# A change to a kernel

A Trainium2 kernel in Tile. Each change is traced through the code before it is run; then its result is given, and at the end why.

## The reference

~~~python
import numpy as np
import jax
import jax.numpy as jnp
def _softmax(x, axis=-1):
    return jax.nn.softmax(x, axis=axis)
def _gelu(x):
    return jax.nn.gelu(x, approximate=True)
def _silu(x):
    return jax.nn.silu(x)
def _sigmoid(x):
    return jax.nn.sigmoid(x)
def _layernorm(x, axis=-1, eps=1e-05):
    m = jnp.mean(x, axis=axis, keepdims=True)
    v = jnp.var(x, axis=axis, keepdims=True)
    return (x - m) / jnp.sqrt(v + eps)
def _scatter_add(tgt, idx, src, axis=0):
    return tgt.at[idx].add(src)
def _segment_sum(src, seg, n):
    return jax.ops.segment_sum(src, seg, n)
kernel_name = 'mk_adaln_ffn_d1_seqx_r4_e85548'
def setup_inputs(seed: int=0):
    np.random.seed(seed)
    _w = jnp.asarray
    def _rec_inputs():
        import jax
        import jax.numpy as jnp
        _rk = jax.random.key(seed)
        x = 7.971e-05 + 1 * jax.random.normal(jax.random.fold_in(_rk, 1), (16, 256, 256), jnp.float32)
        _lenS = 256 - jax.random.randint(jax.random.fold_in(_rk, 7), (16,), 0, max(1, 256 // 4) + 1, jnp.int32)
        _lenS2 = 256 - jax.random.randint(jax.random.fold_in(_rk, 8), (16,), 0, max(1, 256 // 4) + 1, jnp.int32)
        itok_B_0_6 = jax.random.randint(jax.random.fold_in(_rk, 11), (16,), 0, 7, jnp.int32)
        return (x, itok_B_0_6)
    x, itok_B_0_6 = _rec_inputs()
    def _L0_cond_setup():
        import jax, jax.numpy as jnp
        import numpy as np
        N_PROFILES = 8
        HIDDEN = 256
        BOTTLENECK = 128
        EPS = 1e-05
        key = jax.random.key(seed)
        ks = jax.random.split(key, 8)
        B, S, H, K, P = (16, 512, HIDDEN, BOTTLENECK, N_PROFILES)
        down_w = jax.random.normal(ks[0], (P, H, K), dtype=jnp.float32) * (1.0 / np.sqrt(H))
        down_b = jax.random.normal(ks[1], (P, K), dtype=jnp.float32) * 0.01
        up_w = jax.random.normal(ks[2], (P, K, H), dtype=jnp.float32) * (1.0 / np.sqrt(K))
        up_b = jax.random.normal(ks[3], (P, H), dtype=jnp.float32) * 0.01
        ln_g = jnp.ones((P, H), dtype=jnp.float32)
        ln_b = jnp.zeros((P, H), dtype=jnp.float32)
        hidden = jax.random.normal(ks[4], (B, S, H), dtype=jnp.float32)
        profile_ids = jax.random.randint(ks[5], (B,), 0, P)
        return {'hidden': hidden, 'profile_ids': profile_ids, 'down_w': down_w, 'down_b': down_b, 'up_w': up_w, 'up_b': up_b, 'ln_g': ln_g, 'ln_b': ln_b}
    _L0_cond_all = _L0_cond_setup()
    _L0_cond_in = {k: v for k, v in _L0_cond_all.items() if k in ('down_w', 'down_b', 'up_w', 'up_b', 'ln_g', 'ln_b')}
    del _L0_cond_all
    def _L0_ffn_setup():
        import jax, jax.numpy as jnp
        import numpy as np
        TOP_K = 2
        def _mlp(x, w1, b1, w2, b2):
            h = jax.nn.gelu(jnp.einsum('bsd,di->bsi', x, w1) + b1)
            return jnp.einsum('bsi,id->bsd', h, w2) + b2
        key = jax.random.key(seed)
        ks = jax.random.split(key, 8)
        B, S, D, I, E = (2, 512, 256, 1024, 8)
        s_in = 1.0 / np.sqrt(D)
        s_mid = 1.0 / np.sqrt(I)
        return {'x': jax.random.normal(ks[0], (B, S, D), jnp.float32), 'gate_w': jax.random.normal(ks[1], (D, E), jnp.float32) * s_in, 'gate_b': jnp.zeros((E,), jnp.float32), 'sh_w1': jax.random.normal(ks[2], (D, I), jnp.float32) * s_in, 'sh_b1': jnp.zeros((I,), jnp.float32), 'sh_w2': jax.random.normal(ks[3], (I, D), jnp.float32) * s_mid, 'sh_b2': jnp.zeros((D,), jnp.float32), 'ew1': jax.random.normal(ks[4], (E, D, I), jnp.float32) * s_in, 'eb1': jnp.zeros((E, I), jnp.float32), 'ew2': jax.random.normal(ks[5], (E, I, D), jnp.float32) * s_mid, 'eb2': jnp.zeros((E, D), jnp.float32)}
    _L0_ffn_all = _L0_ffn_setup()
    _L0_ffn_in = {k: v for k, v in _L0_ffn_all.items() if k in ('gate_w', 'gate_b', 'sh_w1', 'sh_b1', 'sh_w2', 'sh_b2', 'ew1', 'eb1', 'ew2', 'eb2')}
    del _L0_ffn_all
    return {'x': x, 'itok_B_0_6': itok_B_0_6, 'L0_cond_down_w': _L0_cond_in['down_w'], 'L0_cond_down_b': _L0_cond_in['down_b'], 'L0_cond_up_w': _L0_cond_in['up_w'], 'L0_cond_up_b': _L0_cond_in['up_b'], 'L0_cond_ln_g': _L0_cond_in['ln_g'], 'L0_cond_ln_b': _L0_cond_in['ln_b'], 'L0_ffn_gate_w': _L0_ffn_in['gate_w'], 'L0_ffn_gate_b': _L0_ffn_in['gate_b'], 'L0_ffn_sh_w1': _L0_ffn_in['sh_w1'], 'L0_ffn_sh_b1': _L0_ffn_in['sh_b1'], 'L0_ffn_sh_w2': _L0_ffn_in['sh_w2'], 'L0_ffn_sh_b2': _L0_ffn_in['sh_b2'], 'L0_ffn_ew1': _L0_ffn_in['ew1'], 'L0_ffn_eb1': _L0_ffn_in['eb1'], 'L0_ffn_ew2': _L0_ffn_in['ew2'], 'L0_ffn_eb2': _L0_ffn_in['eb2']}
def reference(x, itok_B_0_6, L0_cond_down_w, L0_cond_down_b, L0_cond_up_w, L0_cond_up_b, L0_cond_ln_g, L0_cond_ln_b, L0_ffn_gate_w, L0_ffn_gate_b, L0_ffn_sh_w1, L0_ffn_sh_b1, L0_ffn_sh_w2, L0_ffn_sh_b2, L0_ffn_ew1, L0_ffn_eb1, L0_ffn_ew2, L0_ffn_eb2):
    import jax
    import jax.numpy as jnp
    def _L0_cond_ref(hidden, profile_ids, down_w, down_b, up_w, up_b, ln_g, ln_b):
        import jax, jax.numpy as jnp
        import numpy as np
        N_PROFILES = 8
        HIDDEN = 256
        BOTTLENECK = 128
        EPS = 1e-05
        Wd = down_w[profile_ids]
        bd = down_b[profile_ids][:, None]
        Wu = up_w[profile_ids]
        bu = up_b[profile_ids][:, None]
        g = ln_g[profile_ids][:, None]
        b = ln_b[profile_ids][:, None]
        z = jax.nn.relu(jnp.einsum('bsh,bhk->bsk', hidden, Wd) + bd)
        y = hidden + jnp.einsum('bsk,bkh->bsh', z, Wu) + bu
        mu = jnp.mean(y, axis=-1, keepdims=True)
        var = jnp.mean(jnp.square(y - mu), axis=-1, keepdims=True)
        return (y - mu) * jax.lax.rsqrt(var + EPS) * g + b
    def _L0_ffn_ref(x, gate_w, gate_b, sh_w1, sh_b1, sh_w2, sh_b2, ew1, eb1, ew2, eb2):
        import jax, jax.numpy as jnp
        import numpy as np
        TOP_K = 2
        def _mlp(x, w1, b1, w2, b2):
            h = jax.nn.gelu(jnp.einsum('bsd,di->bsi', x, w1) + b1)
            return jnp.einsum('bsi,id->bsd', h, w2) + b2
        E = ew1.shape[0]
        router_probs = jax.nn.softmax(jnp.einsum('bsd,de->bse', x, gate_w) + gate_b, axis=-1)
        expert_values, expert_indices = jax.lax.top_k(router_probs, k=TOP_K)
        expert_values = expert_values / (jnp.sum(expert_values, axis=-1, keepdims=True) + 1e-09)
        h = jax.nn.gelu(jnp.einsum('bsd,edi->bsei', x, ew1) + eb1)
        all_outputs = jnp.einsum('bsei,eid->bsed', h, ew2) + eb2
        one_hot = jax.nn.one_hot(expert_indices, E, dtype=x.dtype)
        weights_E = (one_hot * expert_values[..., None]).sum(axis=2)
        moe_out = jnp.einsum('bse,bsed->bsd', weights_E, all_outputs)
        return x + _mlp(x, sh_w1, sh_b1, sh_w2, sh_b2) + moe_out
    x = x + _L0_ffn_ref(_L0_cond_ref(x, itok_B_0_6, L0_cond_down_w, L0_cond_down_b, L0_cond_up_w, L0_cond_up_b, L0_cond_ln_g, L0_cond_ln_b), L0_ffn_gate_w, L0_ffn_gate_b, L0_ffn_sh_w1, L0_ffn_sh_b1, L0_ffn_sh_w2, L0_ffn_sh_b2, L0_ffn_ew1, L0_ffn_eb1, L0_ffn_ew2, L0_ffn_eb2)
    return x
_drawn_inputs = setup_inputs
def setup_inputs(seed=0):
    import zlib
    import numpy as np
    out = dict(_drawn_inputs(seed))
    spreads = {'L0_cond_ln_g': (1.0, 0.2),
     'L0_cond_ln_b': (0.0, 0.1),
     'L0_ffn_gate_b': (0.0, 0.1),
     'L0_ffn_sh_b1': (0.0, 0.1),
     'L0_ffn_sh_b2': (0.0, 0.1),
     'L0_ffn_eb1': (0.0, 0.339),
     'L0_ffn_eb2': (0.0, 0.1)}
    factors = {'L0_cond_down_b': 3.595, 'L0_cond_up_b': 3.505}
    for name, (base, spread) in spreads.items():
        noise = np.random.default_rng([zlib.crc32(name.encode()), seed]).standard_normal(out[name].shape)
        drawn = base * np.exp(spread * noise) if base else spread * noise
        out[name] = jnp.asarray(drawn.astype(out[name].dtype))
    for name, factor in factors.items():
        out[name] = (out[name] * factor).astype(out[name].dtype)
    return out
~~~

## The kernel

This version passes the check below.

~~~python
from contextlib import ExitStack
import concourse.bass as bass
import concourse.tile as tile
from concourse import mybir
from concourse.bass import ds
from concourse.masks import make_identity
from concourse._compat import with_exitstack
F32 = mybir.dt.float32
F16 = mybir.dt.float16
BF16 = mybir.dt.bfloat16
I32 = mybir.dt.int32
AF = mybir.ActivationFunctionType
ALU = mybir.AluOpType
AX = mybir.AxisListType
PSUM = bass.MemoryType.PSUM
DRAM = bass.MemoryType.DRAM
P = 128
NB = 16
S = 256
D = 256
FF = 1024
E = 8
NT = NB * S
NTILE = NT // P
NC = FF // P
KC = D // P
BLK = 256
NBLK = (2 * NT + E * (BLK - 1)) // BLK
NDYN = NBLK - E
NV = E * NT + NDYN * BLK
NBUF = 3
GRPS = (4, 4, 4, 4, 4, 4, 4, 4)
G0 = tuple(sum(GRPS[:g]) for g in range(len(GRPS) + 1))
TG = 1024
P0_AT = 5
RATIO = 1.3
N_ACT = 8
N_TAB = 4
N_AHEAD = 24
ALT = (3, 5, 7)
MANUAL = ('SP',)
SCAT = 2
MID = ()
O_W1 = 0
O_W2 = 2 * KC * FF
WCOLS = O_W2 + 2 * NC * D
TAILF = 11 + D
EXP_MASK = 0x7F800000
S_BITS = float((127 + 14 + 127) << 23)
R_BITS = float(14 << 23)
LN_EPS = 1e-5
RSQRT_SEED = float(0x5F3759DF)
@with_exitstack
def adapter_moe_kernel(
    ctx: ExitStack,
    tc: tile.TileContext,
    x: bass.AP,
    xT: bass.AP,
    ids: bass.AP,
    adp: bass.AP,
    rows: bass.AP,
    lngb: bass.AP,
    gate_w: bass.AP,
    gate_b: bass.AP,
    ew: bass.AP,
    eb2: bass.AP,
    sb2: bass.AP,
    out: bass.AP,
):
    nc = tc.nc
    keep = ctx.enter_context(tc.tile_pool(name="keep", bufs=1))
    hp = ctx.enter_context(tc.tile_pool(name="hp", bufs=2))
    dp = ctx.enter_context(tc.tile_pool(name="dp", bufs=1, space=DRAM))
    ps_a = ctx.enter_context(tc.tile_pool(name="ps_a", bufs=3, space=PSUM))
    ps_y = ctx.enter_context(tc.tile_pool(name="ps_y", bufs=2, space=PSUM))
    ps_t = ctx.enter_context(tc.tile_pool(name="ps_t", bufs=3, space=PSUM))
    scr = dp.tile([E, P, WCOLS], F16, tag="scr", name="scr")
    scrt = dp.tile([E, P, TAILF], F32, tag="scrt", name="scrt")
    xrow = dp.tile([NT, 2 * D], F16, tag="xrow", name="xrow")
    idx = dp.tile([NV, 1], I32, tag="idx", name="idx")
    yrow = dp.tile([2 * NT + NV, D], F32, tag="yrow", name="yrow")
    def const(shape, dt, name):
        return keep.tile(shape, dt, tag=name, name=name)
    base = const([P, NTILE, D], F32, "base")
    xlnT = const([P, NB, 2, KC, S], F16, "xlnT")
    wsh = const([P, WCOLS], F16, "wsh")
    tsh = const([P, 11], F32, "tsh")
    L = const([P, NTILE, E], F32, "L")
    oh = const([P, 2, NTILE, E], F32, "oh")
    m1 = const([P, NTILE], F32, "m1")
    sli = const([P, 2, NTILE], I32, "sli")
    tst = [const([P, TAILF], F32, f"tst{i}") for i in range(NBUF)]
    ident = const([P, P], F16, "ident")
    make_identity(nc, ident)
    def pow2_scales(m, s_bits, r_bits):
        n = m.shape[1]
        e = hp.tile([P, n], I32, tag=f"p2e{n}", name=f"p2e{n}")
        nc.vector.tensor_scalar(m, m, 1e-18, None, ALU.max)
        nc.vector.tensor_scalar(e, m.bitcast(I32), EXP_MASK, None, ALU.bitwise_and)
        nc.vector.tensor_scalar(s_bits.bitcast(I32), e, -1.0, S_BITS, ALU.mult, ALU.add)
        nc.vector.tensor_scalar(r_bits.bitcast(I32), e, R_BITS, None, ALU.subtract)
    def allmax(dst, src):
        nc.gpsimd.partition_all_reduce(dst, src, P, bass.bass_isa.ReduceOp.max)
    ids_sb = const([1, NB], I32, "ids_sb")
    gw32 = const([P, KC, E], F32, "gw32")
    gb_t = const([P, 32], F32, "gb_t")
    sb2_b = const([P, D], F32, "sb2_b")
    gateb_b = const([P, E], F32, "gateb_b")
    amx0 = const([P, 3], F32, "amx0")
    amx = const([P, 3], F32, "amx")
    hbound = const([P, 1], F32, "hbound")
    mx = const([P, 2], F32, "mx")
    sx = const([P, 2], F32, "sx")
    rx = const([P, 2], F32, "rx")
    rlog = const([P, 1], F32, "rlog")
    gw = const([P, 2, KC, E], F16, "gw")
    def x_scales():
        nc.vector.tensor_reduce(amx0[:, 0:1], gb_t[:, 0:16], AX.X, ALU.max, apply_absolute_value=True)
        nc.vector.tensor_reduce(amx0[:, 1:2], gb_t[:, 16:32], AX.X, ALU.max, apply_absolute_value=True)
        nc.vector.tensor_reduce(amx0[:, 2:3], gw32, AX.XY, ALU.max, apply_absolute_value=True)
        allmax(amx, amx0)
        nc.vector.tensor_tensor(hbound, amx[:, 0:1], amx[:, 1:2], ALU.add)
        nc.vector.tensor_scalar(hbound, hbound, 256.0, None, ALU.mult)
        nc.vector.tensor_scalar(mx[:, 0:1], amx[:, 0:1], 16.0, amx[:, 1:2], ALU.mult, ALU.add)
        nc.vector.tensor_copy(mx[:, 1:2], amx[:, 2:3])
        pow2_scales(mx, sx, rx)
        nc.vector.tensor_tensor(rlog, rx[:, 0:1], rx[:, 1:2], ALU.mult)
        nc.vector.tensor_scalar(gw[:, 0], gw32, sx[:, 1:2], None, ALU.mult)
        nc.vector.scalar_tensor_tensor(
            gw[:, 1], gw32, sx[:, 1:2], gw[:, 0], ALU.mult, ALU.subtract
        )
    pooled = []
    def anchor(ins):
        pooled[:] = [getattr(ins, "ins", ins)]
    def rsqrt(pool, r, var, n):
        V = nc.vector
        t = pool.tile([P, n], F32, tag=f"rs_t{n}", name="rs_t")
        a = pool.tile([P, n], F32, tag=f"rs_a{n}", name="rs_a")
        V.tensor_scalar(a, var, LN_EPS, None, ALU.add)
        yield
        V.tensor_scalar(
            r.bitcast(I32), a.bitcast(I32), -0.5, RSQRT_SEED, ALU.mult, ALU.add
        )
        yield
        for _ in range(3):
            V.scalar_tensor_tensor(t, r, -0.5, r, ALU.mult, ALU.mult)
            yield
            V.tensor_tensor(t, t, a, ALU.mult)
            yield
            V.scalar_tensor_tensor(r, t, 1.5, r, ALU.add, ALU.mult)
            yield
    half = const([P, 2], F32, "half")
    nc.gpsimd.memset(half, 0.5)
    warm = const([P, 2], F32, "warm")
    def mlp_steps(xin, w, tail, evac, act_hi=False):
        hh = hp.tile([P, 2, NC, BLK], F16, tag="hh", name="hh")
        w1 = w[:, O_W1 : O_W1 + 2 * KC * FF].rearrange("p (l k f) -> p l k f", l=2, k=KC)
        w2 = w[:, O_W2 : O_W2 + 2 * NC * D].rearrange("p (l c d) -> p l c d", l=2, c=NC)
        st = {}
        def g1(c):
            if c % 4 == 0:
                st["h"] = hp.tile([P, 4, BLK], F32, tag="h32", name="h32")
            h32 = st["h"]
            pa = ps_a.tile([P, BLK], F32, tag="pa", name="pa")
            seq = [(wl, xl, k) for k in range(KC) for wl, xl in ((0, 0), (0, 1), (1, 0))]
            for i, (wl, xl, k) in enumerate(seq):
                nc.tensor.matmul(
                    pa,
                    w1[:, wl, k, c * P : (c + 1) * P],
                    xin[:, xl, k, :],
                    start=i == 0,
                    stop=i == len(seq) - 1,
                )
            nc.scalar.activation(
                h32[:, c % 4, :],
                pa,
                AF.Gelu_apprx_tanh,
                bias=tail[:, c : c + 1],
                scale=tail[:, 8:9],
            )
            if c % 4 == 3:
                hi = hh[:, 0, c - 3 : c + 1, :]
                if act_hi:
                    nc.scalar.activation(hi, h32, AF.Copy, scale=tail[:, 9:10])
                else:
                    nc.vector.tensor_scalar(hi, h32, tail[:, 9:10], None, ALU.mult)
                later.append(
                    lambda: nc.vector.scalar_tensor_tensor(
                        hh[:, 1, c - 3 : c + 1, :], h32, tail[:, 9:10], hi,
                        ALU.mult, ALU.subtract,
                    )
                )
        def g2(c):
            if c == 0:
                st["py"] = ps_y.tile([P, 2, D], F32, tag="py", name="py")
            py = st["py"]
            t = c // 4
            seq = [
                (hl, wl, k)
                for k in range((c % 4) * 2, (c % 4) * 2 + 2)
                for hl, wl in ((0, 0), (0, 1), (1, 0))
            ]
            for i, (hl, wl, k) in enumerate(seq):
                mm = nc.tensor.matmul(
                    py[:, t, :],
                    hh[:, hl, k, t * P : (t + 1) * P],
                    w2[:, wl, k, :],
                    start=c % 4 == 0 and i == 0,
                    stop=c % 4 == 3 and i == len(seq) - 1,
                )
                last_mm[:] = [getattr(mm, "ins", mm)]
            if c == 7:
                later.append(lambda: evac(py))
        return g1, g2
    pend = []
    last_mm = []
    later = []
    def settle(n):
        for f in later[:n]:
            f()
        del later[:n]
    def unit_steps(unit):
        g1, g2 = unit
        prev = pend.pop() if pend else None
        pend.append(g2)
        for c in range(NC):
            n = len(later)
            g1(c)
            settle(n)
            yield
            if prev is not None:
                n = len(later)
                prev(c)
                settle(n)
                if c == NC - 1:
                    settle(9)
                yield
    def run_unit(unit):
        for _ in unit_steps(unit):
            pass
    def flush():
        g2 = pend.pop()
        settle(9)
        for c in range(NC):
            g2(c)
        settle(9)
    def shared_unit(b, act_hi=False):
        def evac(py):
            dst = base[:, 2 * b : 2 * b + 2, :]
            nc.vector.scalar_tensor_tensor(dst, py, tsh[:, 10:11], dst, ALU.mult, ALU.add)
        return mlp_steps(xlnT[:, b], wsh, tsh, evac, act_hi)
    wst = []
    junk = [xlnT[:, NB - 2 : NB].rearrange("p b l k s -> p (b l k s)")]
    def alloc_wst(pool):
        i = len(wst)
        wst.append(pool.tile([P, WCOLS], F16, tag=f"wst{i}", name=f"wst{i}", bufs=1))
    def prep_half(e, h):
        n = 2056 - 8 * h
        if e in ALT:
            o = 2 * 1024 + h * 2 * 2056
            t = xlnT.rearrange("p b l k s -> p (b l k s)")[:, o : o + 2 * n].bitcast(F32)
        else:
            t = wp.tile([P, 2056], F32, tag="wf", name="wf", bufs=2)
        nc.sync.dma_start(t[:, 0:n], ew[e, :, h * 2056 : h * 2056 + n])
        return t
    def prep_load(e):
        return [prep_half(e, h) for h in range(2)]
    class Prep:
        def __init__(self, e, wf):
            self.e, self.wf = e, wf
            self.m0 = wp.tile([P, 3], F32, tag="m0", name="m0")
            self.m = wp.tile([P, 3], F32, tag="m", name="m")
            self.sc = wp.tile([P, 3], F32, tag="sc", name="sc")
            self.rc = wp.tile([P, 3], F32, tag="rc", name="rc")
            self.tl = wp.tile([P, 11], F32, tag="tl", name="tl")
        def square(self, h):
            o = 2 * h
            nc.scalar.activation(
                junk[0], self.wf[h][:, 0:2048], AF.Square, accum_out=self.m0[:, o : o + 1]
            )
        def bmax(self):
            nc.vector.tensor_reduce(
                self.m0[:, 1:2], self.wf[0][:, 2048:2056], AX.X, ALU.max,
                apply_absolute_value=True,
            )
        def root(self, h):
            m0, o = self.m0, 2 * h
            nc.gpsimd.tensor_tensor(m0[:, o : o + 1], m0[:, o : o + 1], half[:, 0:1], ALU.pow)
        def reduce(self, lo, hi):
            allmax(self.m[:, lo:hi], self.m0[:, lo:hi])
        def hscale(self):
            m = self.m
            nc.vector.tensor_scalar(m[:, 1:2], m[:, 0:1], hbound, m[:, 1:2], ALU.mult, ALU.add)
        def scales(self, lo, hi):
            pow2_scales(self.m[:, lo:hi], self.sc[:, lo:hi], self.rc[:, lo:hi])
        def tail1(self, tl):
            nc.vector.tensor_copy(tl[:, 0:8], self.wf[0][:, 2048:2056])
            nc.vector.tensor_tensor(tl[:, 8:9], rx[:, 0:1], self.rc[:, 0:1], ALU.mult)
            nc.vector.tensor_copy(tl[:, 9:10], self.sc[:, 1:2])
        def tail2(self, tl):
            rc = self.rc
            nc.vector.tensor_tensor(tl[:, 10:11], rc[:, 1:2], rc[:, 2:3], ALU.mult)
        def scale_steps(self):
            self.square(0)
            yield
            self.square(1)
            yield
            self.bmax()
            nc.gpsimd.tensor_tensor(
                self.m0[:, 0:3:2], self.m0[:, 0:3:2], half, ALU.pow
            )
            self.reduce(0, 3)
            yield
            self.hscale()
            self.scales(0, 3)
            self.tail1(self.tl)
            self.tail2(self.tl)
            yield
        def weights(self):
            return wsh if self.e == E else wst[self.e % NBUF]
        def hi(self, h):
            w, o = self.weights(), (O_W1, O_W2)[h]
            nc.scalar.activation(
                w[:, o : o + 2048], self.wf[h][:, 0:2048], AF.Copy,
                scale=self.sc[:, 2 * h : 2 * h + 1],
            )
        def lo(self, h):
            w, o = self.weights(), (O_W1, O_W2)[h]
            nc.vector.scalar_tensor_tensor(
                w[:, o + 2048 : o + 4096], self.wf[h][:, 0:2048],
                self.sc[:, 2 * h : 2 * h + 1], w[:, o : o + 2048], ALU.mult, ALU.subtract,
            )
        def split_steps(self):
            e, tail = self.e, tst[self.e % NBUF]
            nc.vector.tensor_copy(tail[:, 0:11], self.tl)
            nc.sync.dma_start(tail[:, 11 : 11 + D], eb2[e : e + 1, :].partition_broadcast(P))
            for h in range(2):
                self.hi(h)
                yield
                self.lo(h)
                yield
        def steps(self):
            yield from self.scale_steps()
            yield from self.split_steps()
    def run(steps):
        for _ in steps:
            pass
    def store_split(e):
        for o in (O_W1, O_W2):
            nc.sync.dma_start(scr[e, :, o : o + 4096], wst[e % NBUF][:, o : o + 4096])
        nc.sync.dma_start(scrt[e], tst[e % NBUF])
    def adapter_load(ap, b, early=None):
        xt = ap.tile([P, 2, D], F32, tag="xt", name="xt", bufs=6)
        nc.sync.dma_start(xt, x[b * S : (b + 1) * S, :].rearrange("(t p) d -> p t d", p=P))
        xTt = ap.tile([P, KC, S], F32, tag="xTt", name="xTt", bufs=4)
        nc.sync.dma_start(xTt, xT[b])
        if early is not None:
            early()
        pid = nc.sync.value_load(ids_sb[0:1, b : b + 1], min_val=0, max_val=7)
        wa = ap.tile([P, 513], F32, tag="wa", name="wa", bufs=4)
        nc.sync.dma_start(wa, adp[ds(pid, 1)].rearrange("o p f -> (o p) f"))
        rw = ap.tile([P, 3, D], F32, tag="rw", name="rw", bufs=6)
        nc.sync.dma_start(
            rw.rearrange("p r d -> p (r d)"), rows[ds(pid, 1), :].partition_broadcast(P)
        )
        return xt, xTt, wa, rw
    def adapter_x(ap, loaded):
        y, xTt, wa, rw = loaded
        anchor(nc.gpsimd.tensor_tensor(y, y, rw[:, 0:1, :].broadcast_to([P, 2, D]), ALU.add))
        return y, xTt, wa, rw
    def adapter_z(ap, loaded):
        y, xTt, wa, rw = loaded
        pz = ps_t.tile([P, S], F32, tag="pt", name="pz")
        for k in range(KC):
            nc.tensor.matmul(
                pz, wa[:, k * P : (k + 1) * P], xTt[:, k, :], start=k == 0, stop=k == KC - 1
            )
        zT = ap.tile([P, S], F32, tag="zT", name="zT")
        return zT, lambda: nc.scalar.activation(zT, pz, AF.Relu, bias=wa[:, 512:513])
    def adapter_up(loaded, zT):
        wa = loaded[2]
        py = ps_t.tile([P, 2, D], F32, tag="pt", name="pya")
        for t in range(2):
            nc.tensor.matmul(
                py[:, t, :], zT[:, t * P : (t + 1) * P], wa[:, 256:512], start=True, stop=True
            )
        return py
    def adapter_stats(ap, loads, pys):
        n = len(loads)
        st = ap.tile([P, 2 * n, 6], F32, tag=f"st{n}", name="st")
        mv = ap.tile([P, 2 * n, 2], F32, tag=f"mv{n}", name="mv")
        rstd = ap.tile([P, 2 * n], F32, tag=f"rstd{n}", name="rstd")
        for i in range(n):
            y = loads[i][0]
            nc.vector.tensor_tensor(y, pys[i], y, ALU.add)
            yield 600
            for t in range(2):
                nc.vector.bn_stats(st[:, 2 * i + t, :], y[:, t, :])
                yield 335
        for j in range(2 * n):
            nc.vector.bn_aggr(mv[:, j, :], st[:, j, :])
            yield
        yield from rsqrt(ap, rstd, mv[:, :, 1], 2 * n)
        for i in range(n):
            y, xTt, wa, rw = loads[i]
            yield (rw, y, mv[:, 2 * i : 2 * i + 2, :], rstd[:, 2 * i : 2 * i + 2])
    def adapter_ln(b, st):
        rw, y, mv, rstd = st
        xn = base[:, 2 * b : 2 * b + 2, :]
        for t in range(2):
            nc.vector.scalar_tensor_tensor(
                y[:, t, :], y[:, t, :], mv[:, t, 0:1], rw[:, 1, :], ALU.subtract, ALU.mult
            )
            yield 396
        for t in range(2):
            nc.vector.scalar_tensor_tensor(
                xn[:, t, :], y[:, t, :], rstd[:, t : t + 1], rw[:, 2, :], ALU.mult, ALU.add
            )
            yield 396
    def adapter_hi(ap, b):
        hl = ap.tile([P, 2, 2, D], F16, tag="hl", name="hl")
        xn = base[:, 2 * b : 2 * b + 2, :]
        nc.scalar.activation(hl[:, :, 0, :], xn, AF.Copy, scale=sx[:, 0:1])
        return hl
    def adapter_lo(b, hl):
        xn = base[:, 2 * b : 2 * b + 2, :]
        ins = nc.vector.scalar_tensor_tensor(
            hl[:, :, 1, :], xn, sx[:, 0:1], hl[:, :, 0, :], ALU.mult, ALU.subtract
        )
        nc.sync.dma_start(
            xrow[b * S : (b + 1) * S, :].rearrange("(t p) f -> p t f", p=P),
            hl.rearrange("p t l d -> p t (l d)"),
        )
        return getattr(ins, "ins", ins)
    def adapter_T(b, hl):
        pt = ps_t.tile([P, 2, KC, S], F16, tag="pt", name="ptx")
        for t in range(2):
            for l in range(2):
                for k in range(KC):
                    nc.tensor.transpose(
                        pt[:, l, k, t * P : (t + 1) * P],
                        hl[:, t, l, k * P : (k + 1) * P],
                        ident,
                    )
        return lambda: nc.scalar.activation(xlnT[:, b], pt, AF.Copy)
    def gate(b):
        pg = ps_t.tile([P, 2, E], F32, tag="pt", name="pg")
        for t in range(2):
            tok = slice(t * P, (t + 1) * P)
            seq = [(xl, wl, k) for k in range(KC) for xl, wl in ((0, 0), (0, 1), (1, 0))]
            for i, (xl, wl, k) in enumerate(seq):
                nc.tensor.matmul(
                    pg[:, t, :], xlnT[:, b, xl, k, tok], gw[:, wl, k, :],
                    start=i == 0, stop=i == len(seq) - 1,
                )
        return lambda: nc.vector.scalar_tensor_tensor(
            L[:, 2 * b : 2 * b + 2, :], pg, rlog,
            gateb_b.unsqueeze(1).broadcast_to([P, 2, E]), ALU.mult, ALU.add,
        )
    def iota_f(n, name, base=0, step=1, cm=0, dt=F32):
        ti = const([P, n], I32, name + "_i")
        nc.gpsimd.iota(ti, pattern=[[step, n]], base=base, channel_multiplier=cm)
        if dt is I32:
            return ti
        tf = const([P, n], dt, name)
        nc.vector.tensor_copy(tf, ti)
        return tf
    rev8 = iota_f(E, "rev8", base=E, step=-1)
    vbase = iota_f(E, "vbase", step=NT)
    iota128 = iota_f(P, "iota128", dt=F16)
    iota_p = iota_f(1, "iota_p", cm=1)
    tokid = iota_f(2 * NTILE, "tokid", step=P, cm=1, dt=I32)
    ltri = const([P, P], F16, "ltri")
    nc.vector.tensor_scalar(ltri, iota128, iota_p, None, ALU.is_gt)
    ones = const([P, P], F16, "ones")
    nc.vector.memset(ones, 1.0)
    mc = const([P, len(GRPS) + 1, E], F16, "mc")
    nc.vector.memset(mc[:, 0, :], 0.0)
    def route_top(rp, g):
        V = nc.vector
        j0, GRP = G0[g], GRPS[g]
        TJ = [P, GRP, E]
        js = slice(j0, j0 + GRP)
        rev_b = rev8.unsqueeze(1).broadcast_to(TJ)
        def rt(shape, dt, name):
            return rp.tile(shape, dt, tag=name, name=name)
        def first_max(src, m, o):
            i = rt([P, GRP], F32, "imax")
            t = rt(TJ, F32, "fm")
            V.tensor_reduce(m, src, AX.X, ALU.max)
            yield
            V.tensor_tensor(t, src, m.unsqueeze(2).broadcast_to(TJ), ALU.is_ge)
            yield
            V.tensor_tensor(t, t, rev_b, ALU.mult)
            yield
            V.tensor_reduce(i, t, AX.X, ALU.max)
            yield
            V.tensor_tensor(o, rev_b, i.unsqueeze(2).broadcast_to(TJ), ALU.is_equal)
            yield
        Lg = L[:, js, :]
        yield from first_max(Lg, m1[:, js], oh[:, 0, js, :])
        L2 = rt(TJ, F32, "L2")
        V.scalar_tensor_tensor(L2, oh[:, 0, js, :], -3.0e38, Lg, ALU.mult, ALU.add)
        yield
        m2 = rt([P, GRP], F32, "m2")
        yield from first_max(L2, m2, oh[:, 1, js, :])
        M = rt(TJ, F16, "M")
        V.tensor_tensor(M, oh[:, 0, js, :], oh[:, 1, js, :], ALU.add)
        yield
        ms = rt([P, E], F32, "ms")
        V.tensor_reduce(ms, M.rearrange("p j e -> p e j"), AX.X, ALU.add)
        yield
        V.tensor_tensor(mc[:, g + 1, :], mc[:, g, :], ms, ALU.add)
        yield
        yield M
    def route(rp, g):
        for v in route_top(rp, g):
            if v is not None:
                M = v
            yield None
        yield from route_slots(rp, g, M)
    def route_slots(rp, g, M):
        V = nc.vector
        j0, GRP = G0[g], GRPS[g]
        TJ = [P, GRP, E]
        js = slice(j0, j0 + GRP)
        def rt(shape, dt, name):
            return rp.tile(shape, dt, tag=name, name=name)
        pr = ps_t.tile(TJ, F32, tag="pt", name="pr")
        nc.tensor.matmul(pr, ltri, M, start=True, stop=False)
        for j in range(GRP - 1):
            n = GRP - 1 - j
            nc.tensor.matmul(
                pr[:, j + 1 :, :], ones, M[:, j : j + 1, :].broadcast_to([P, n, E]),
                start=False, stop=False,
            )
        nc.tensor.matmul(
            pr, ones, mc[:, g : g + 1, :].broadcast_to(TJ), start=False, stop=True
        )
        slot = rt(TJ, F32, "slot")
        V.tensor_tensor(slot, pr, vbase.unsqueeze(1).broadcast_to(TJ), ALU.add)
        yield
        t2 = rt([P, 2, GRP, E], F32, "t2")
        V.tensor_tensor(
            t2, oh[:, :, js, :], slot.unsqueeze(1).broadcast_to([P, 2, GRP, E]), ALU.mult
        )
        yield
        sl = rt([P, 2, GRP], F32, "sl")
        V.tensor_reduce(sl, t2, AX.X, ALU.add)
        yield
        V.tensor_copy(sli[:, :, js], sl)
        yield
        todo.extend((c, j) for j in range(j0, j0 + GRP) for c in range(2))
    todo = []
    def scatter_ids(n):
        for _ in range(min(n, len(todo))):
            c, j = todo.pop(0)
            with tc.issue_after(pooled[0]):
                ins = nc.gpsimd.indirect_dma_start(
                    out=idx[:, :],
                    out_offset=bass.IndirectOffsetOnAxis(ap=sli[:, c, j : j + 1], axis=0),
                    in_=tokid[:, c * NTILE + j : c * NTILE + j + 1],
                    in_offset=None,
                )
            apart("isc", ins)
    def apart(group, ins):
        ins = getattr(ins, "ins", ins)
        tc.declare_no_dep(ins, group=group, reason="rows of the scatters differ")
        tc.add_to_no_dep_group(group, ins)
    meta = const([P, 2, NDYN], I32, "meta")
    itab = const([P, 2, NBLK], I32, "itab")
    gtab = const([P, 2, NBLK], I32, "gtab")
    NTH = NT // BLK
    thr = iota_f(NTH, "thr", step=BLK)
    io8 = iota_f(E, "io8")
    ios = iota_f(NDYN, "ios")
    q1 = const([P, 1], F32, "q1")
    nc.vector.tensor_scalar(q1, iota_p, float(E), None, ALU.subtract)
    isdyn = const([P, 1], F32, "isdyn")
    nc.vector.tensor_scalar(isdyn, iota_p, float(E), None, ALU.is_ge)
    stat_row = const([P, 1], F32, "stat_row")
    nc.vector.tensor_scalar(stat_row, iota_p, float(E), float(NTH), ALU.is_lt, ALU.mult)
    nc.vector.tensor_tensor(stat_row, stat_row, iota_p, ALU.mult)
    vrow = const([P, E], F32, "vrow")
    nc.vector.tensor_scalar(vrow, vbase, 1.0 / BLK, 1.0, ALU.mult, ALU.add)
    ident32 = const([P, P], F32, "ident32")
    nc.vector.tensor_copy(ident32, ident)
    counted = []
    def block_table(rp, ahead):
        V = nc.vector
        def rt(shape, dt, name):
            return rp.tile(shape, dt, tag=name, name=name)
        pc = ps_t.tile([P, E], F32, tag="pt", name="pc")
        mm = nc.tensor.matmul(pc, ones, mc[:, len(GRPS), :], start=True, stop=True)
        counted.append(getattr(mm, "ins", mm))
        cnt = rt([P, E], F32, "cnt")
        V.tensor_copy(cnt, pc)
        c1 = rt([P, E, NTH], F32, "c1")
        V.tensor_tensor(
            c1,
            cnt.unsqueeze(2).broadcast_to([P, E, NTH]),
            thr.unsqueeze(1).broadcast_to([P, E, NTH]),
            ALU.is_gt,
        )
        nb = rt([P, E], F32, "nb")
        V.tensor_reduce(nb, c1[:, :, 1:], AX.X, ALU.add)
        ea = rt([P, E], F32, "ea")
        eb = rt([P, E], F32, "eb")
        V.tensor_copy(ea, nb)
        ends, dst = ea, eb
        for sh in (1, 2, 4):
            V.tensor_copy(dst[:, 0:sh], ends[:, 0:sh])
            V.tensor_tensor(dst[:, sh:], ends[:, sh:], ends[:, : E - sh], ALU.add)
            ends, dst = dst, ends
        off = rt([P, E], F32, "off")
        V.tensor_tensor(off, nb, ends, ALU.subtract)
        V.tensor_tensor(off, off, vrow, ALU.add)
        ce = rt([P, E], F32, "ce")
        ebp = rt([P, 1], F32, "ebp")
        row = rt([P, 1], F32, "row")
        inv = rt([P, 1], F32, "inv")
        rowi = rt([P, 1], I32, "rowi")
        V.tensor_scalar(ce, ends, q1, None, ALU.is_le)
        V.tensor_reduce(ebp, ce, AX.X, ALU.add)
        V.scalar_tensor_tensor(ce, io8, ebp, off, ALU.is_equal, ALU.mult)
        V.tensor_reduce(row, ce, AX.X, ALU.add)
        V.tensor_scalar(inv, ebp, float(E), float(E * NTH), ALU.is_equal, ALU.mult)
        V.tensor_tensor(row, row, inv, ALU.add)
        V.tensor_scalar(row, row, q1, isdyn, ALU.add, ALU.mult)
        V.tensor_scalar(row, row, stat_row, float(NV // BLK - 1), ALU.add, ALU.min)
        V.tensor_copy(rowi, row)
        itT = rt([P, BLK], I32, "itT")
        nc.gpsimd.indirect_dma_start(
            out=itT[:, :],
            out_offset=None,
            in_=idx.rearrange("(r c) o -> r (c o)", c=BLK),
            in_offset=bass.IndirectOffsetOnAxis(ap=rowi[:, 0:1], axis=0),
        )
        itf = rt([P, BLK], F32, "itf")
        V.tensor_copy(itf, itT)
        with tc.issue_after(counted[0]):
            ahead()
        pi = ps_t.tile([P, 2, P], F32, tag="pt", name="pi")
        with tc.issue_after(last_mm[0]):
            for t in range(2):
                nc.tensor.transpose(pi[:, t, :], itf[:, t * P : (t + 1) * P], ident32)
        V.tensor_copy(itab, pi[:, :, 0:NBLK])
        V.tensor_scalar(gtab, itab, NT - 1, None, ALU.bitwise_and)
        TD = [P, NDYN, E]
        c2 = rt(TD, F32, "c2")
        V.tensor_tensor(
            c2,
            ends.unsqueeze(1).broadcast_to(TD),
            ios.unsqueeze(2).broadcast_to(TD),
            ALU.is_le,
        )
        ext = rt([P, NBUF + NDYN], F32, "ext")
        V.tensor_copy(ext[:, 0:NBUF], io8[:, E - NBUF : E])
        V.tensor_reduce(ext[:, NBUF:], c2, AX.X, ALU.add)
        V.tensor_scalar(ext[:, NBUF:], ext[:, NBUF:], float(E - 1), None, ALU.min)
        chg = rt([P, NDYN], F32, "chg")
        V.tensor_tensor(chg, ext[:, NBUF:], ext[:, 0:NDYN], ALU.not_equal)
        V.tensor_copy(meta[:, 0, :], ext[:, NBUF:])
        V.tensor_copy(meta[:, 1, :], chg)
    w1t = const([P, NTILE], F32, "w1t")
    w2t = const([P, NTILE], F32, "w2t")
    def top2_weights(rp):
        V = nc.vector
        T8 = [P, NTILE, E]
        def rt(shape, name):
            return rp.tile(shape, F32, tag=name, name=name, bufs=1)
        tmp = rt(T8, "tmp")
        ex = rt(T8, "ex")
        V.tensor_tensor(tmp, L, m1.unsqueeze(2).broadcast_to(T8), ALU.subtract)
        nc.scalar.activation(ex, tmp, AF.Exp)
        rs = rt([P, NTILE], "rs")
        V.tensor_reduce(rs, ex, AX.X, ALU.add)
        V.reciprocal(rs, rs)
        pv = rt([P, 2, NTILE], "pv")
        for c in range(2):
            V.tensor_tensor(tmp, ex, oh[:, c], ALU.mult)
            V.tensor_reduce(pv[:, c, :], tmp, AX.X, ALU.add)
            V.tensor_tensor(pv[:, c, :], pv[:, c, :], rs, ALU.mult)
        den = rt([P, NTILE], "den")
        V.tensor_tensor(den, pv[:, 0, :], pv[:, 1, :], ALU.add)
        V.tensor_scalar(den, den, 1e-9, None, ALU.add)
        V.reciprocal(den, den)
        V.tensor_tensor(w1t, pv[:, 0, :], den, ALU.mult)
        V.tensor_tensor(w2t, pv[:, 1, :], den, ALU.mult)
    alloc_wst(keep)
    wp = ctx.enter_context(tc.tile_pool(name="wp", bufs=2))
    with tc.tile_pool(name="ap", bufs=2) as ap, tc.tile_pool(name="rp", bufs=1) as rp:
        fill = xlnT[:, NB - 3].rearrange("p l k s -> p (l k s)").bitcast(I32)[:, 0 : NV // P]
        nc.gpsimd.iota(fill, pattern=[[1, NV // P]], base=2 * NT, channel_multiplier=NV // P)
        def shared_steps():
            for b in range(NB):
                for _ in unit_steps(shared_unit(b, act_hi=b < N_ACT)):
                    yield False
                yield True
        fillers = shared_steps()
        clock = {"pe": 0.0, "dve": 0.0}
        delayed = []
        def at(k, f):
            delayed.append([k, f])
            return delayed[-1]
        def force(d):
            if d in delayed:
                delayed.remove(d)
                d[1]()
        def substep():
            next(fillers)
            clock["pe"] += 650
            clock["dve"] += 190
            scatter_ids(SCAT)
            for d in list(delayed):
                d[0] -= 1
                if d[0] <= 0:
                    delayed.remove(d)
                    d[1]()
        def dve(ns):
            clock["dve"] += ns
            while clock["pe"] < clock["dve"] * RATIO:
                substep()
        def pe(ns, k=0):
            clock["pe"] += ns
            for _ in range(k):
                substep()
        def merge(*gens):
            res = [[] for _ in gens]
            live = list(range(len(gens)))
            while live:
                for g in list(live):
                    v = next(gens[g], "end")
                    if v == "end":
                        live.remove(g)
                    elif v is None or isinstance(v, int):
                        dve(v or 75)
                    else:
                        res[g].append(v)
            return res
        def chain(*gens):
            for g in gens:
                yield from g
        def call(f, ns=75):
            f()
            yield ns
        def whole_unit():
            while not next(fillers, True):
                pass
        ET = mybir.EngineType
        ALLE = {ET.SP, ET.PE, ET.DVE, ET.Activation}
        ld, hl, ys = {}, {}, {}
        with tc.manual_schedule(engines=ALLE | {ET.Pool}):
            nc.scalar.activation(warm, half, AF.Gelu_apprx_tanh)
            nc.sync.dma_start(ids_sb, ids)
            def first():
                nc.sync.dma_start(gb_t, lngb)
                nc.sync.dma_start(gw32, gate_w)
            ld[0] = adapter_load(ap, 0, first)
            wf = [prep_half(E, 0)]
            ld[1] = adapter_load(ap, 1)
            wf.append(prep_half(E, 1))
            nc.sync.dma_start(gateb_b, gate_b.partition_broadcast(P))
            nc.sync.dma_start(idx.rearrange("(p c) o -> p (c o)", p=P), fill)
            ld[2] = adapter_load(ap, 2)
            ld[3] = adapter_load(ap, 3)
            x_scales()
            def up(b):
                z, f = adapter_z(ap, ld[b])
                f()
                return adapter_up(ld[b], z)
            def now(gen):
                return [v for v in gen if not (v is None or isinstance(v, int))]
            adapter_x(ap, ld[0])
            py = up(0)
            ps = Prep(E, wf)
            ps.square(0)
            (ys[0],) = now(adapter_stats(ap, [ld[0]], [py]))
            ps.bmax()
            ps.root(0)
            ps.reduce(0, 2)
            now(adapter_ln(0, ys.pop(0)))
            hl[0] = adapter_hi(ap, 0)
            py = up(1)
            ps.square(1)
            ps.hscale()
            ps.scales(0, 2)
            adapter_lo(0, hl[0])
            adapter_x(ap, ld[1])
            ps.root(1)
            ps.reduce(2, 3)
            ps.hi(0)
            adapter_T(0, hl[0])()
            ps.tail1(tsh)
            ps.lo(0)
            ps.scales(2, 3)
            ps.tail2(tsh)
            (ys[1],) = now(adapter_stats(ap, [ld[1]], [py]))
            ps.hi(1)
            now(adapter_ln(1, ys.pop(1)))
            hl[1] = adapter_hi(ap, 1)
            ps.lo(1)
            started = adapter_lo(1, hl[1])
            adapter_x(ap, ld[2])
            adapter_x(ap, ld[3])
        with tc.manual_schedule(engines={ET.SP}):
            NP = NB // 2
            lev, pys, preps = [], [], None
            def rest(n):
                for _ in range(n):
                    yield 0
            def ups(bs, n):
                yield from rest(n)
                zs = []
                for b in bs:
                    z, f = adapter_z(ap, ld[b])
                    pe(1708)
                    zs.append((b, z, at(2, f)))
                    yield 0
                yield from rest(3)
                for b, z, d in zs:
                    force(d)
                    pys.append(adapter_up(ld[b], z))
                    pe(1708)
                    yield 0
            def norm(bs, n):
                yield from rest(n)
                for i, b in enumerate(bs):
                    for j, ns in enumerate(adapter_ln(b, ys[b])):
                        yield ns
                        if i and j == 1:
                            hl[bs[0]] = adapter_hi(ap, bs[0])
                adapter_lo(bs[0], hl[bs[0]])
                yield 663
                hl[bs[1]] = adapter_hi(ap, bs[1])
                yield from rest(3)
                adapter_lo(bs[1], hl[bs[1]])
                yield 663
            def prep_calls():
                for _ in range(3):
                    yield from rest(4)
                    next(preps, None)
                    yield 0
            def step(p):
                nonlocal lev, pys, preps
                if p + 1 < NP:
                    for b in (2 * p + 2, 2 * p + 3):
                        ld[b] = adapter_load(ap, b)
                        adapter_x(ap, ld[b])
                if p == P0_AT:
                    preps = Prep(0, prep_load(0)).steps()
                if p == 1:
                    at(1, adapter_T(1, hl[1]))
                    pe(856, 1)
                for f in lev:
                    f()
                lev = []
                segs = []
                if p < NP:
                    segs.append(None)
                if 4 * (p - 1) in G0[1:] and p - 2 < NP:
                    g = G0.index(4 * (p - 1)) - 1
                    segs.append(route(rp, g))
                if 1 < p and p - 1 < NP:
                    segs.append(norm((2 * p - 2, 2 * p - 1), 7 if p < NP else 0))
                if p + 1 < NP:
                    segs.append(ups((2 * p + 2, 2 * p + 3), 9))
                if preps is not None:
                    segs.append(prep_calls())
                old = pys
                pys = []
                if p < NP:
                    segs[0] = adapter_stats(ap, [ld[2 * p], ld[2 * p + 1]], old)
                res = merge(*segs)
                if p < NP:
                    ys[2 * p], ys[2 * p + 1] = res[0]
                if p - 1 < NP:
                    ds_ = []
                    if p > 1:
                        for b in (2 * p - 2, 2 * p - 1):
                            ds_.append(at(1, adapter_T(b, hl[b])))
                            pe(856, 1)
                    pe(0, 1)
                    for d in ds_:
                        force(d)
                    for b in (2 * p - 2, 2 * p - 1):
                        lev.append(gate(b))
                        pe(300)
                if preps is not None:
                    next(preps, None)
            with tc.issue_after(started):
                merge(ups((2, 3), 0))
                step(1)
            for p in range(2, NP + 3):
                step(p)
            while delayed:
                substep()
            print("A used", clock)
            if preps is not None:
                run(preps)
            scatter_ids(99)
            nc.sync.dma_start(sb2_b, sb2.partition_broadcast(P))
            def ahead():
                for _ in range(N_AHEAD):
                    next(fillers)
            block_table(rp, ahead)
        with tc.issue_after(counted[0]):
            for _ in range(N_TAB):
                whole_unit()
    junk[0] = xlnT[:, 0:2].rearrange("p b l k s -> p (b l k s)")
    cp = ctx.enter_context(tc.tile_pool(name="cp", bufs=3))
    alloc_wst(cp)
    alloc_wst(cp)
    last_gather = []
    def block_gather(s):
        xg = cp.tile([P, 2, 2 * D], F16, tag="xg", name="xg", bufs=4)
        for t in range(2):
            ins = nc.gpsimd.indirect_dma_start(
                out=xg[:, t, :],
                out_offset=None,
                in_=xrow[:, :],
                in_offset=bass.IndirectOffsetOnAxis(ap=gtab[:, t, s : s + 1], axis=0),
            )
        last_gather[:] = [getattr(ins, "ins", ins)]
        return xg
    def block_weights(s):
        q = s - E
        e = nc.sync.value_load(meta[0:1, 0, q : q + 1], min_val=0, max_val=E - 1)
        chg = nc.sync.value_load(meta[0:1, 1, q : q + 1], min_val=0, max_val=1)
        kw = dict(cond=chg, cond_hint=False)
        src = scr[ds(e, 1)].rearrange("o p f -> (o p) f")
        w = wst[s % NBUF]
        nc.sync.dma_start(tst[s % NBUF], scrt[ds(e, 1)].rearrange("o p f -> (o p) f"), **kw)
        for lo in (O_W1, O_W2):
            nc.sync.dma_start(w[:, lo : lo + 4096], src[:, lo : lo + 4096], **kw)
    def block_T(xg):
        pt = ps_t.tile([P, 2, KC, BLK], F16, tag="pt", name="ptg")
        for t in range(2):
            for l in range(2):
                for k in range(KC):
                    o = l * D + k * P
                    nc.tensor.transpose(
                        pt[:, l, k, t * P : (t + 1) * P], xg[:, t, o : o + P], ident
                    )
        xgT = cp.tile([P, 2, KC, BLK], F16, tag="xgT", name="xgT", bufs=2)
        nc.vector.tensor_copy(xgT, pt)
        return xgT
    def block_unit(s, xgT):
        tail = tst[s % NBUF]
        def evac(py):
            ysb = cp.tile([P, 2, D], F32, tag="ysb", name="ysb", bufs=2)
            nc.vector.scalar_tensor_tensor(
                ysb, py, tail[:, 10:11],
                tail[:, 11 : 11 + D].unsqueeze(1).broadcast_to([P, 2, D]),
                ALU.mult, ALU.add,
            )
            for t in range(2):
                ins = nc.gpsimd.indirect_dma_start(
                    out=yrow[:, :],
                    out_offset=bass.IndirectOffsetOnAxis(ap=itab[:, t, s : s + 1], axis=0),
                    in_=ysb[:, t, :],
                    in_offset=None,
                )
                apart("ysc", ins)
        return mlp_steps(xgT, wst[s % NBUF], tail, evac)
    def combine_load(g):
        yl = wst[g % NBUF].bitcast(F32).rearrange("p (c j d) -> p c j d", c=2, d=D)
        for c in range(2):
            r0 = c * NT + g * TG
            nc.sync.dma_start(
                yl[:, c], yrow[r0 : r0 + TG, :].rearrange("(j p) d -> p j d", p=P)
            )
        return yl
    def combine(b, yl):
        for t in range(2):
            j = 2 * b + t
            for c, w in ((0, w1t), (1, w2t)):
                nc.vector.scalar_tensor_tensor(
                    base[:, j, :], yl[:, c, j % (TG // P), :], w[:, j : j + 1], base[:, j, :],
                    ALU.mult, ALU.add,
                )
        nc.sync.dma_start(
            out[b * S : (b + 1) * S, :].rearrange("(t p) d -> p t d", p=P),
            base[:, 2 * b : 2 * b + 2, :],
        )
    def add_x(b):
        xr = cp.tile([P, 2, D], F32, tag="xr", name="xr", bufs=2)
        nc.sync.dma_start(xr, x[b * S : (b + 1) * S, :].rearrange("(t p) d -> p t d", p=P))
        bb = base[:, 2 * b : 2 * b + 2, :]
        nc.gpsimd.tensor_tensor(bb, bb, xr, ALU.add)
        nc.gpsimd.tensor_tensor(bb, bb, sb2_b.unsqueeze(1).broadcast_to([P, 2, D]), ALU.add)
    with tc.manual_schedule(engines={ET.SP}):
        xg = {s: block_gather(s) for s in range(3)}
        run(Prep(1, prep_load(1)).steps())
        nxt = Prep(2, prep_load(2))
        store_split(0)
        store_split(1)
        run(nxt.scale_steps())
        xgT = {0: block_T(xg.pop(0))}
        for s in range(NBLK):
            if s + 3 < NBLK:
                xg[s + 3] = block_gather(s + 3)
            for n, _ in enumerate(unit_steps(block_unit(s, xgT.pop(s)))):
                if n == 6 and s + 1 < NBLK:
                    xgT[s + 1] = block_T(xg.pop(s + 1))
            e = s + 2
            if e < E:
                if e + 1 < E:
                    wf = prep_load(e + 1)
                run(nxt.split_steps())
                store_split(e)
                if e + 1 < E:
                    nxt = Prep(e + 1, wf)
                    run(nxt.scale_steps())
            elif e < NBLK:
                block_weights(e)
            if s in MID:
                whole_unit()
            if s == 12:
                top2_weights(cp)
            if s > 12 and s - 13 < NB:
                with tc.issue_after(last_gather[0]):
                    add_x(s - 13)
        with tc.issue_after(last_mm[0]):
            for _ in fillers:
                pass
            flush()
            yl = {g: combine_load(g) for g in range(NBUF)}
            for b in range(NB):
                g = b * S // TG
                if b * S % TG == 0 and g not in yl:
                    yl[g] = combine_load(g)
                combine(b, yl[g])
def _layout(i):
    import numpy as np
    a = {k: np.asarray(v) for k, v in i.items()}
    x = a["x"]
    pre, ffn = "L0_cond_", "L0_ffn_"
    wd = a[pre + "down_w"].reshape(8, KC, P, P).transpose(0, 2, 1, 3).reshape(8, P, KC * P)
    adp = np.concatenate([wd, a[pre + "up_w"], a[pre + "down_b"][:, :, None]], axis=2)
    rows = np.concatenate([a[pre + "up_b"], a[pre + "ln_g"], a[pre + "ln_b"]], axis=1)
    lngb = np.concatenate(
        [a[pre + "ln_g"].reshape(P, 16), a[pre + "ln_b"].reshape(P, 16)], axis=1
    )
    w1 = np.concatenate([a[ffn + "ew1"], a[ffn + "sh_w1"][None]])
    w2 = np.concatenate([a[ffn + "ew2"], a[ffn + "sh_w2"][None]])
    b1 = np.concatenate([a[ffn + "eb1"], a[ffn + "sh_b1"][None]])
    n = E + 1
    ew = np.concatenate(
        [
            w1.reshape(n, KC, P, FF).transpose(0, 2, 1, 3).reshape(n, P, KC * FF),
            b1.reshape(n, NC, P).transpose(0, 2, 1),
            w2.reshape(n, NC, P, D).transpose(0, 2, 1, 3).reshape(n, P, NC * D),
        ],
        axis=2,
    )
    return {
        "x": x.reshape(NT, D),
        "xT": x.reshape(NB, S, KC, P).transpose(0, 3, 2, 1),
        "ids": a["itok_B_0_6"].reshape(1, NB),
        "adp": adp,
        "rows": rows,
        "lngb": lngb,
        "gate_w": a[ffn + "gate_w"].reshape(KC, P, E).transpose(1, 0, 2),
        "gate_b": a[ffn + "gate_b"].reshape(1, E),
        "ew": ew,
        "eb2": a[ffn + "eb2"],
        "sb2": a[ffn + "sh_b2"].reshape(1, D),
    }
def kernel(**inputs):
    import numpy as _np
    import concourse.bacc as _bacc
    import concourse.tile as _tile
    from concourse import mybir as _mybir
    from concourse.bass_utils import run_bass_kernel_spmd as _run
    nc = _bacc.Bacc("TRN2", target_bir_lowering=False, num_devices=1)
    arrays, args = {}, []
    for name, a in _layout(inputs).items():
        a = _np.ascontiguousarray(a)
        arrays[f"in_{name}_dram"] = a
        args.append(
            nc.dram_tensor(
                f"in_{name}_dram", a.shape, _mybir.dt.from_np(a.dtype), kind="ExternalInput"
            ).ap()
        )
    args.append(nc.dram_tensor("out_0_dram", (NT, D), F32, kind="ExternalOutput").ap())
    with _tile.TileContext(nc) as tc:
        adapter_moe_kernel(tc, *args)
    r = _run(nc, [arrays], core_ids=[0])
    return r.results[0]["out_0_dram"].reshape(NB, S, D)
~~~

## The check

Each version is built for the chip and then run in the instruction-level simulator with its race detector on. The run must end, and the outputs must be finite and agree with the reference within bounds. A version can fail by a data race, a semaphore race, a deadlock, NaN or inf, wrong values, a read of memory that it has not written, or a refusal by the build. The simulator fills memory that was never written with NaN and refuses most reads of bytes that still belong to an earlier tile. Tile gives a tile its slot at its first write; tiles of one tag take their slots in the order in which the code first writes them, while other ready work may be reordered; a deadlock over slots is found when the kernel is built.

## Change 1, to the kernel above

~~~diff
--- before.py
+++ after.py
@@ -35,7 +35,7 @@
 P0_AT = 5
 RATIO = 1.3
 N_ACT = 8
-N_TAB = 4
+N_TAB = 2
 N_AHEAD = 24
 ALT = (3, 5, 7)
 MANUAL = ('SP',)
~~~

### Trace

1. The single hunk sets `N_TAB` from 4 to 2. It bounds only `for _ in range(N_TAB): whole_unit()` after `block_table`. No tag, shape or bank changes. Two shared units move from there to `for _ in fillers: pass` near the end, so their reads of `xlnT`, `wsh`, `tsh` and their updates of `base` come later in program order.

2. Which `xlnT` bytes are overwritten in between? `junk[0]` becomes `xlnT[:, 0:2]`, batches 0 and 1. For experts 3, 5, 7, `prep_half` uses `o = 2 * 1024 + h * 2 * 2056`. Half 0 covers elements 2048 to 6160. Half 1 has n = 2048 and covers 6160 to 10256. A batch holds 2·2·256 = 1024 elements, so batch 10 loses elements 10240 to 10255. Every shared unit 0 to 10 must therefore issue its `g1` matmuls before these loads. `MID = ()` supplies no units inside the block loop.

3. Question: how many units are issued beforehand? Unit 0 has `prev` None, so it takes 8 yields plus `yield True`, 9 calls. Each later unit takes 17. Unit k ends at call 9 + 17k: unit 8 at 145, unit 10 at 179.

4. The phase A calls follow from `clock`. A yield of 0 or None costs 75 through `dve(v or 75)`.
 - `adapter_stats`: 2·(600 + 670) + 4·75 + 11·75 = 3665, for p = 1..7.
 - `route`: 15 + 4 yields = 1425, for p = 2..9.
 - `norm`: 8·396 + 2·663 + 3·75 = 4719, plus 525 when p < 8, so 5244 for p = 2..7 and 4719 at p = 8.
 - `ups`: 16·75 = 1200 for p = 1..6, plus 525 for the initial call.
 - `prep_calls`: 15·75 = 1125 for p = 5..10.

5. DVE sum: 525 + 4865 (p = 1) + 3·11534 (p = 2..4) + 2·12659 (p = 5, 6) + 11459 + 7269 + 2550 + 1125 = 87713. PE sum without substeps: seven `ups` at 4·1708 = 47824; p = 1 gives 856 + 600; p = 2..8 give 7·(2·856 + 600) = 16184. The total is 65464.

6. A substep adds 650 to PE and 190 to DVE, a gain of 650 − 247 = 403. The loop needs 65464 + 650N ≥ 1.3·(87713 + 190N), so 403N ≥ 48563 and N = 121 (the quotient is 120.5). Do forced substeps leave a surplus? After the p = 8 merge the surplus is below 403. Its tail adds 2312 + 3·403 = 3521, and p = 9 and 10 consume 1.3·3675 = 4777. The minimum therefore holds. `delayed` is empty by then, because every entry was forced or run.

7. `ahead` makes 24 calls: 121 + 24 = 145, exactly the True that ends unit 8. The first `whole_unit` then runs all of unit 9 and the second all of unit 10, ending at 179. Units 0 to 10 are issued, which is just what step 2 requires. Units 11 to 15 remain, and their batches begin at element 11264, above 10256.

8. Could a deferred closure of unit 10 still read `xlnT`? The `later` entries read `h32`, `hi` and `py`; the pending `g2` reads `hh` and `wsh`. None reads `xlnT`. Prep 3's load is traced after block 0, so Tile sees unit 10's reads before that write and emits the wait.

9. Do the late units find their operands? `wsh` and `tsh` are written only by `Prep(E, wf)`; `wst[e % NBUF]` holds separate tiles. The earlier junk range, batches 14 and 15, serves only expert 0's squares, traced before `adapter_T` fills those batches; the iota in batch 13 likewise precedes its fill.

10. Is `base` safe? Units 11 and 12 now evacuate after `add_x` on GpSimd. Each is a read and write of `base`, tracked in traced order, and the additions commute up to rounding. `combine` follows `flush()`, so all sixteen evacuations precede it.

11. Slots: `hh`, `h32`, `pa` and `py` rotate in the same code order, and `pend` passes one `g2` along as at any unit boundary. The tail's `issue_after(last_mm[0])` points to an already issued matmul, so it closes no cycle. No SP transfer is added.

12. The riskiest access is expert 3's staging load over batch 10. The second `whole_unit()` closes it, with no unit to spare: one call fewer in phase A would spoil it. The count gives 121, and a pass is forecast.

Verdict before the run: it passes the check (chance of passing: 88 in 100).

### Result

The version passed the check.

## Why change 1 passed

A near version produced NaN or inf:

~~~text
NonfiniteError: xlnT_78 has 18 nan elements, 0.054931640625%
~~~

From that version to this one:

~~~diff
--- before.py
+++ after.py
@@ -37,5 +37,5 @@
 N_ACT = 8
 N_TAB = 2
-N_AHEAD = 20
+N_AHEAD = 24
 ALT = (3, 5, 7)
 MANUAL = ('SP',)
~~~

The riskiest place is expert 3's staging load after block 0. With `o = 2 * 1024 + h * 2 * 2056` it fills `xlnT` elements 2048 to 10255, ending 16 elements into batch 10, which starts at 10240. Shared units 0 to 10 must therefore be issued first. Phase A makes 121 filler calls; `N_AHEAD = 24` brings them to 145, the end of unit 8, and `for _ in range(N_TAB): whole_unit()` adds units 9 and 10.

With `N_AHEAD = 20` the calls stop at 141, inside unit 8. The two `whole_unit()` calls then finish only units 8 and 9. Unit 10 is left to `for _ in fillers: pass`, after the alternate experts have staged F32 weights over batch 10, likely expert 7's by then.

The message fits: 18 NaN at 0.0549 % means 32768 elements, one [128, 256] slice such as `xin[:, xl, k, :]`. So few fit 16 overwritten columns whose F32 bits are read as F16. The rule is Tile's: it orders accesses as traced, so a load traced before a read supplies its bytes.

On a chip. No chip run of this version is shown, and a pass in the simulator leaves that open.

The trace in hindsight. Steps 2 to 7 decided it: 121 + 24 = 145, then 162 and 179. The phase A sums recount to the same 87713, 65464 and 121. The near run agrees: failing at 20 and passing at 24 confines phase A to 121 to 124 calls, so at most three calls are spare, and none by the count.

Step 9 is false in "serves only expert 0's squares": `ps = Prep(E, wf)` also squares into that first junk range, twice, likewise before batches 14 and 15 are filled. No step rested on left-out lines. The pass settles the doubts about `base` and the slots in the simulator.

To carry over. When a change lowers the number of work units issued before a buffer is reused as staging, count the units issued and compare the last one with the highest element the staging load overwrites, to the element.
